# A change to a kernel

A Trainium2 kernel in Tile. Each change is traced through the code before it is run; then its result is given, and at the end why.

## The inputs

From the reference program:

~~~python
kernel_name = 'mk_decoder_postln_d1_seqx_r4_4fc5f6'
~~~

The reference program's inputs, by name, type and shape:

~~~text
x: float32 [2, 512, 1024]
ctx_4096: float32 [2, 1024, 1024]
L0_attn_wq: float32 [4096, 1024]
L0_attn_wk: float32 [1024, 1024]
L0_attn_wv: float32 [1024, 1024]
L0_attn_wo: float32 [1024, 4096]
L0_xattn_x1_scale: float32 [1]
L0_xattn_x1_zp: float32 [1]
L0_xattn_x2_scale: float32 [1]
L0_xattn_x2_zp: float32 [1]
L0_ffn_w_gate: float32 [2752, 1024]
L0_ffn_w_up: float32 [2752, 1024]
L0_ffn_w_down: float32 [1024, 2752]
~~~

## The kernel

This version passes the check below. Parts that the changes do not touch are left out, as marked.

~~~python
from contextlib import ExitStack
import concourse.bass as bass
import concourse.tile as tile
from concourse import mybir
from concourse.bass import ts
from concourse.masks import make_identity
from concourse._compat import with_exitstack
F32 = mybir.dt.float32
BF16 = mybir.dt.bfloat16
I32 = mybir.dt.int32
F32R = mybir.dt.float32r
AF = mybir.ActivationFunctionType
ALU = mybir.AluOpType
AX = mybir.AxisListType
PSUM = bass.MemoryType.PSUM
P = 128
B = 2
N = 512
NT = B * N
D = 1024
KC = D // P
NTT = NT // P
TPB = N // P
NQ = 32
NKV = 8
G = NQ // NKV
M = 1024
INTER = 2752
NCHUNK = INTER // P
REST = INTER - NCHUNK * P
# ... lines 31 to 36 stand in the diff
QMID = 128.0
MASKED = -3.0e38
def inverse_root(nc, pool, ve):
    sd = pool.tile([P, 1], F32, tag="ln_sd", name="ln_sd")
    nc.scalar.activation(sd, ve, AF.Sqrt)
    r0 = pool.tile([P, 1], F32, tag="ln_r0", name="ln_r0")
    nc.vector.reciprocal(r0, sd)
    c = pool.tile([P, 1], F32, tag="ln_c", name="ln_c")
    nc.vector.scalar_tensor_tensor(c, r0, r0, ve, ALU.mult, ALU.mult)
    nc.vector.tensor_scalar(c, c, -0.5, 1.5, ALU.mult, ALU.add)
    r = pool.tile([P, 1], F32, tag="ln_r", name="ln_r")
    nc.vector.tensor_tensor(r, r0, c, ALU.mult)
    return r
def layer_norm(nc, pool, x):
    stats = pool.tile([P, 2, 6], F32, tag="ln_stats", name="ln_stats")
    for h in range(2):
        nc.vector.bn_stats(stats[:, h, :], x[:, ts(h, HALF)])
# ... lines 54 to 56 left out
    nc.vector.tensor_scalar(ve, mv[:, 1:2], LN_EPS, None, ALU.add)
    r = inverse_root(nc, pool, ve)
    nc.vector.tensor_scalar(x, x, mv[:, 0:1], r, ALU.subtract, ALU.mult)
def strassen_right(nc, pool, x, name):
    b11, b12, b21, b22 = (x[:, ts(k, KH), ts(n, NH)] for k in range(2) for n in range(2))
    t = pool.tile([P, 3, KH, NH], F32, tag="t", name=name)
    t1, t2, t4 = (t[:, k] for k in range(3))
    nc.vector.tensor_tensor(t1, b12, b11, ALU.subtract)
    nc.vector.tensor_tensor(t2, b22, t1, ALU.subtract)
    nc.vector.tensor_tensor(b12, b22, b12, ALU.subtract)
    nc.vector.tensor_tensor(t4, b21, t2, ALU.subtract)
    return b11, b21, b22, t4, t1, t2, b12
def strassen_left(nc, pool, w, name):
    a11, a12, a21, a22 = (w[:, h, ts(k, KH)] for h in range(2) for k in range(2))
    s = pool.tile([P, 3, KH, P], F32, tag="s", name=name)
    s1, s2, s4 = (s[:, k] for k in range(3))
    nc.vector.tensor_tensor(s1, a21, a22, ALU.add)
    nc.vector.tensor_tensor(s2, s1, a11, ALU.subtract)
    nc.vector.tensor_tensor(a21, a11, a21, ALU.subtract)
    nc.vector.tensor_tensor(s4, a12, s2, ALU.subtract)
    return a11, a12, s4, a22, s1, s2, a21
def strassen(nc, psum, work, left, right, outs, name):
    c11, c12, c21, c22 = outs
    def product(ps, k, start):
        for c in range(KH):
            nc.tensor.matmul(ps, left[k - 1][:, c, :], right[k - 1][:, c, :],
                             start=start and c == 0, stop=c == KH - 1, skip_group_check=True)
    one, two = (psum.tile([P, NH], F32, tag="p", name=f"prod{h}_{name}") for h in range(2))
    p1, u2, u3 = (work.tile([P, NH], F32, tag=f"st{k}", name=f"st{k}_{name}", bufs=1) for k in range(3))
    product(one, 1, True)
    nc.scalar.copy(p1, one)
    yield
    product(two, 6, True)
    nc.vector.tensor_tensor(u2, two, p1, ALU.add)
    yield
    product(one, 2, False)
    nc.scalar.copy(c11, one)
    yield
    product(two, 7, False)
    nc.vector.tensor_tensor(u3, two, p1, ALU.add)
    yield
    three = psum.tile([P, NH], F32, tag="p", name=f"prod2_{name}")
    product(three, 5, True)
    nc.vector.tensor_tensor(c22, three, u3, ALU.add)
    yield
    product(two, 4, False)
    nc.vector.tensor_tensor(c21, two, p1, ALU.add)
    yield
    product(three, 3, False)
    nc.vector.tensor_tensor(c12, three, u2, ALU.add)
    yield
# ... lines 108 to 128 stand in the diff
        kvpool = ctx.enter_context(tc.tile_pool(name="a_kv", bufs=2))
        work = ctx.enter_context(tc.tile_pool(name="a_work", bufs=2))
# ... lines 131 to 142 stand in the diff
            _, g, j = order[n]
            w = wpool.tile([P, 2, KC, P], F32, tag="w", name=f"w_{n}")
            for h in range(2):
                src = (wv_d if h else wk_d)[g] if j == 0 else wq_d[g * G + 2 * (j - 1) + h]
                nc.sync.dma_start(out=w[:, h], in_=src)
            weights[n] = w
# ... lines 149 to 177 stand in the diff
            for c in range(KC):
                for h in range(2):
                    nc.tensor.matmul(ps[h], weights[0][:, h, c], x0[:, c], start=c == 0, stop=c == KC - 1)
            for h in range(2):
                nc.scalar.copy(outs[h], ps[h])
            load_weight(2)
            prepare(1)
            right[0] = strassen_right(nc, tpool, x0, "t_0")
        def project(n):
            b, g, j = order[n]
            if j == 0:
                c1 = kT[b, g] = kvpool.tile([P, N], F32, tag="kT", name=f"kT_{n}")
                c2 = vT[b, g] = kvpool.tile([P, N], F32, tag="vT", name=f"vT_{n}", bufs=1)
            else:
                c1, c2 = (qpool.tile([P, N], F32, tag="qT", name=f"qT_{n}_{h}") for h in range(2))
                qT[b, g, 2 * j - 2], qT[b, g, 2 * j - 1] = c1, c2
            if n == 0:
                project_first((c1, c2))
                yield
                return
            outs = c1[:, :NH], c1[:, NH:], c2[:, :NH], c2[:, NH:]
            for k, _ in enumerate(strassen(nc, ps_p, work, lefts.pop(n), right[b], outs, n)):
                if k == 0:
                    prepare(n + 1)
                elif k == 5:
                    load_weight(n + 2)
                yield
        def transpose_v(b, g):
            ps = ps_t.tile([P, TPB, P], F32, tag="t", name=f"vtr_{b}_{g}")
            for i in range(TPB):
                nc.tensor.transpose(ps[:, i, :], vT[b, g][:, ts(i, P)], ident)
            v[b, g] = kvpool.tile([P, TPB, P], F32, tag="v", name=f"v_{b}_{g}")
            nc.scalar.copy(v[b, g], ps)
# ... lines 211 to 217 left out
        def scores(b, g, i):
# ... lines 219 to 222 left out
            for h in range(G):
                nc.tensor.matmul(
                    ps[:, h, :width], qT[b, g, h][:, ts(i, P)], kT[b, g][:, lo : lo + width],
# ... lines 226 to 231 left out
            nc.vector.copy_predicated(
                s, mask_i.unsqueeze(1).to_broadcast([P, G, P]), ps[:, :, width - P : width]
            )
            top = work.tile([P, G], F32, tag="top", name=f"top_{b}_{g}_{i}")
            nc.vector.tensor_reduce(top, s, AX.X, ALU.max)
            nc.vector.tensor_scalar(top, top, -QSCALE, None, ALU.mult)
            total = work.tile([P, G], F32, tag="total", name=f"total_{b}_{g}_{i}")
            for h in range(G):
# ... lines 240 to 243 left out
            inv = work.tile([P, G], F32, tag="inv", name=f"inv_{b}_{g}_{i}")
            nc.vector.reciprocal(inv, total)
            nc.vector.tensor_tensor(s, s, inv.unsqueeze(2).to_broadcast([P, G, P]), ALU.mult)
            return s
        def transpose_p(b, g, i, s):
            ps = ps_t.tile([P, G, P], F32, tag="t", name=f"pt_{b}_{g}_{i}")
            for h in range(G):
                nc.tensor.transpose(ps[:, h, :], s[:, h, :], ident)
            cur = work.tile([P, G, P], F32, tag="cur", name=f"cur_{b}_{g}_{i}", bufs=1)
            if i == 0:
                nc.vector.tensor_copy(cur, ps)
                return cur, None
            prev = work.tile([P, G, P], F32, tag="prev", name=f"prev_{b}_{g}_{i}", bufs=1)
# ... lines 257 to 302 stand in the diff
        for k in range(4):
            nc.sync.dma_start(out=par[:, k : k + 1], in_=sc_d[k].partition_broadcast(P))
        self.inv = inv = one.tile([P, 4], F32, tag="inv", name="inv")
        nc.vector.reciprocal(inv[:, 0:1], par[:, 0:1])
        nc.vector.reciprocal(inv[:, 2:3], par[:, 2:3])
        self.s12 = one.tile([P, 1], F32, tag="s12", name="s12")
        nc.vector.tensor_tensor(self.s12, par[:, 0:1], par[:, 2:3], ALU.mult)
        self.c12 = c12 = one.tile([P, 2], F32, tag="c12", name="c12")
        for k in range(2):
            nc.vector.tensor_scalar(c12[:, k : k + 1], par[:, 2 * k + 1 : 2 * k + 2], -1.0, QMID, ALU.mult, ALU.add)
        self.kcc = one.tile([P, 1], F32, tag="kcc", name="kcc")
        nc.vector.scalar_tensor_tensor(self.kcc, c12[:, 0:1], float(M), c12[:, 1:2], ALU.mult, ALU.mult)
        self.down = one.tile([P, 1], F32, tag="down", name="down")
        nc.vector.memset(self.down, -(RND + QMID))
        self.a2, self.base = {}, {}
    def quantise(self, src, k, tmp, out, total=None):
        nc, inv, par = self.nc, self.inv, self.par
        nc.vector.tensor_scalar(tmp, src, inv[:, 2 * k : 2 * k + 1], par[:, 2 * k + 1 : 2 * k + 2], ALU.mult, ALU.add)
        nc.vector.tensor_scalar(tmp, tmp, 0.0, 255.0, ALU.max, ALU.min)
        nc.vector.tensor_scalar(tmp, tmp, RND, None, ALU.add)
        nc.scalar.activation(out, tmp, AF.Identity, bias=self.down, accum_out=total)
    def context(self, b):
        nc = self.nc
        one, raw, work, ps_p = self.pools
        a2 = self.a2[b] = []
        for c in range(KC):
            r = raw.tile([P, D], F32, tag="raw", name=f"raw_{b}_{c}")
            nc.sync.dma_start(out=r, in_=self.ctx_d[b, ts(c, P), :])
            a = one.tile([P, D], BF16, tag=f"a2_{c}", name=f"a2_{b}_{c}")
            self.quantise(r, 1, r, a)
            a2.append(a)
            yield
        base = self.base[b] = one.tile([P, D], F32, tag="base", name=f"base_{b}")
        for e in range(2):
            ps = ps_p.tile([P, HALF], F32, tag="p", name=f"cs_{b}_{e}")
            for c in range(KC):
# ... lines 339 to 348 stand in the diff
            tmp = raw.tile([P, D], F32, tag="raw", name=f"tmp_{t}")
            a1 = work.tile([P, D], BF16, tag="a1", name=f"a1_{t}", bufs=1)
            rows = work.tile([P, 1], F32, tag="rows", name=f"rows_{t}")
            self.quantise(x, 0, tmp, a1, rows)
            nc.vector.tensor_tensor(rows, rows, self.c12[:, 1:2], ALU.mult)
            yield
            a1T = work.tile([P, KC, P], BF16, tag="a1T", name=f"a1T_{t}", bufs=1)
            ps = ps_p.tile([P, KC, P], BF16, tag="p", name=f"q_{t}")
            for c in range(KC):
                nc.tensor.transpose(ps[:, c, :], a1[:, ts(c, P)], self.ident_bf)
            nc.scalar.copy(a1T, ps)
            yield
            for e in range(2):
                half = ts(e, HALF)
                ps = ps_p.tile([P, HALF], F32, tag="p", name=f"m_{t}_{e}")
                for c in range(KC):
                    nc.tensor.matmul(ps, a1T[:, c, :], a2[c][:, half], start=c == 0, stop=c == KC - 1)
                nc.vector.scalar_tensor_tensor(tmp[:, half], ps, rows, base[:, half], ALU.add, ALU.add)
                nc.vector.scalar_tensor_tensor(x[:, half], tmp[:, half], self.s12, x[:, half], ALU.mult, ALU.add)
            layer_norm(nc, work, x)
            yield
            for e in range(2):
                ps = ps_p.tile([P, KC // 2, P], F32, tag="p", name=f"x2_{t}_{e}")
# ... lines 372 to 390 stand in the diff
        def load_factors(u):
            m = units[u][1]
            w = wbig.tile([P, 7, KH, P], F32, tag="wbig", name=f"wgu_{u}")
            if m == NCHUNK:
                rest = w.rearrange("p a c i -> p (a c) i")[:, :KC]
                nc.sync.dma_start(out=rest, in_=rest_d)
                return rest
            nc.sync.dma_start(out=w[:, 0:2], in_=wgu_d[m, :, 0].rearrange("p (j c) i -> p j c i", j=2))
            nc.sync.dma_start(out=w[:, 2], in_=wgu_d[m, :, 1, KH:])
# ... lines 400 to 411 stand in the diff
            rows = P if m < NCHUNK else REST
            if rows < P:
                nc.gpsimd.memset(w[rows:], 0.0)
            nc.sync.dma_start(out=w[:rows], in_=wd_d[m * P : m * P + rows, :])
        def split(u):
            hi, lo = (wdp.tile([P, D], F32R, tag=tag, name=f"{tag}_{u}") for tag in ("hi", "lo"))
            nc.scalar.copy(hi, raw[u])
            nc.vector.tensor_tensor(lo, raw[u], hi.bitcast(F32), ALU.subtract)
            halves[u] = (hi, lo)
        def activate(u, g, up, h, g_to=None):
            n = g.shape[-1]
            if u not in acts:
                acts[u] = inter.tile([P, N], F32R, tag="act", name=f"act_{u}")
            act = acts[u] if h is None else acts[u][:, ts(h, NH)]
            a = work.tile([P, N], F32, tag="a", name=f"sg_{u}_{h}")[:, :n]
            nc.scalar.activation(a, g, AF.Sigmoid, scale=1.0 / 128.0)
            if g_to is None:
# ... lines 429 to 433 left out
            a = work.tile([P, N], F32, tag="a", name=f"mag_{u}_{h}")[:, :n]
            r = work.tile([P, N], F32, tag="r", name=f"rnd_{u}_{h}", bufs=1)[:, :n]
            nc.scalar.activation(a, g, AF.Abs)
            nc.scalar.activation(g, g, AF.Sign)
            nc.vector.tensor_scalar(r, a, RND, RND, ALU.add, ALU.subtract)
            nc.vector.tensor_tensor(a, r, a, ALU.is_gt)
            nc.vector.tensor_tensor(r, r, a, ALU.subtract)
            nc.vector.tensor_tensor(act, r, g, ALU.mult)
        def gate_up_tiles(u, h=None):
            n = N if h is None else NH
            return [work.tile([P, N], F32, tag=tag, name=f"{tag}_{u}_{h}")[:, :n] for tag in ("g", "u")]
        def rest_unit(u, b, h=None):
            n, cols = (N, slice(None)) if h is None else (NH, ts(h, NH))
            g, up = gate_up_tiles(u, h)
            nc.gpsimd.memset(g[REST:], 0.0)
            nc.gpsimd.memset(up[REST:], 0.0)
            ps = ps_gu.tile([P, N], F32, tag="p", name=f"rest_{u}_{h}")[:, :n]
            for c in range(KC):
                nc.tensor.matmul(ps, left[u][:, c], x2T[b][:, c, cols], start=c == 0, stop=c == KC - 1)
            nc.scalar.copy(g[:REST], ps[:REST])
            nc.scalar.copy(up[:REST], ps[REST:])
            activate(u, g, up, h)
        def whole_unit(u, b, h):
            pg, pu = (ps_gu.tile([P, NH], F32, tag="p", name=f"whole{k}_{u}_{h}") for k in range(2))
            for ps, w in zip((pg, pu), left[u]):
                for c in range(KC):
# ... lines 460 to 475 stand in the diff
                nc.vector.tensor_copy(acc[t][:, ts(e, HALF)], ps)
            else:
                nc.vector.tensor_tensor(acc[t][:, ts(e, HALF)], ps, acc[t][:, ts(e, HALF)], ALU.add)
# ... lines 479 to 485 stand in the diff
            nc.scalar.activation(y, y, AF.Sign)
            nc.vector.tensor_scalar(r, a, 128.0, RND, ALU.min, ALU.add)
            nc.vector.scalar_tensor_tensor(a, r, RND, a, ALU.subtract, ALU.is_gt)
            nc.vector.scalar_tensor_tensor(r, r, RND, a, ALU.subtract, ALU.subtract)
            nc.vector.tensor_tensor(r, r, y, ALU.mult)
            total = work.tile([P, 1], F32, tag="total", name=f"total_{t}")
            nc.vector.scalar_tensor_tensor(x, r, 127.0, x, ALU.min, ALU.add, accum_out=total)
            mean = work.tile([P, 1], F32, tag="mean", name=f"mean_{t}")
            nc.vector.tensor_scalar(mean, total, -1.0 / D, None, ALU.mult)
            nc.scalar.activation(y, x, AF.Square, bias=mean, accum_out=total)
            ve = work.tile([P, 1], F32, tag="ve", name=f"ve_{t}")
            nc.vector.tensor_scalar(ve, total, 1.0 / D, LN_EPS, ALU.mult, ALU.add)
            rs = inverse_root(nc, work, ve)
            shift = work.tile([P, 1], F32, tag="shift", name=f"shift_{t}")
            nc.vector.tensor_tensor(shift, mean, rs, ALU.mult)
            nc.scalar.activation(x, x, AF.Identity, bias=shift, scale=rs)
            nc.sync.dma_start(out=out[ts(t, P), :], in_=x)
        left[0] = load_factors(0)
        right, todo = {}, []
        for u, (b, m) in enumerate(units[:split_at]):
            load_down(u)
            if u + 1 < split_at:
                left[u + 1] = load_factors(u + 1)
            else:
                load_tail()
            if m == 0:
                right[b] = strassen_right(nc, tpool, x2T[b], f"t2_{b}")
            if m == NCHUNK:
                rest_unit(u, b)
            else:
                g, up = gate_up_tiles(u)
# ... lines 517 to 564 stand in the diff
    nc.vector.tensor_copy(ident_bf, ident)
    ones_bf = const.tile([P, P], BF16, tag="ones_bf", name="ones_bf")
    nc.gpsimd.memset(ones_bf, 1.0)
    ones = const.tile([P, P], F32, tag="ones", name="ones")
    nc.gpsimd.memset(ones, 1.0)
    mask = const.tile([P, P], F32, tag="mask", name="mask")
    nc.gpsimd.affine_select(
        out=mask, in_=ones, compare_op=ALU.is_ge, fill=0.0, base=0, pattern=[[-1, P]], channel_multiplier=1
    )
    mask_i = const.tile([P, P], I32, tag="mask_i", name="mask_i")
    nc.vector.tensor_copy(mask_i, mask)
    keep_cur = const.tile([P, P], F32, tag="keep_cur", name="keep_cur")
    nc.gpsimd.affine_select(
        out=keep_cur, in_=ones, compare_op=ALU.is_ge, fill=0.0, base=0, pattern=[[1, P]], channel_multiplier=-1
    )
    keep_prev = const.tile([P, P], F32, tag="keep_prev", name="keep_prev")
# ... lines 581 to 589 stand in the diff
        ctx.enter_context(tc.tile_pool(name="b_one", bufs=1)),
        ctx.enter_context(tc.tile_pool(name="b_raw", bufs=1)),
# ... lines 592 to 603 stand in the diff
            w = pool.tile([P, 2, 2, 2, P], F32, tag="w", name=f"raw_{m}_{k}")
            for h in range(2):
                for j in range(2):
                    c = j * KH + k
                    nc.sync.dma_start(out=w[:, h, j], in_=wgu[m, :, h, c : c + 2])
            return w
        ahead = load(*steps[0])
        for n, (m, k) in enumerate(steps):
            w = ahead
            if n + 1 < len(steps):
                ahead = load(*steps[n + 1])
# ... lines 615 to 621 stand in the diff
            nc.vector.tensor_tensor(s3_, a11, a21, ALU.subtract)
            nc.vector.tensor_tensor(s4_, a12, s2_, ALU.subtract)
# ... lines 624 to 645 stand in the diff
    from concourse.bass_utils import run_bass_kernel_spmd
    a = {k: np.asarray(v) for k, v in inputs.items()}
    x = a["x"].reshape(NT, D)
    def heads(w, n):
        return w.reshape(n, P, KC, P).transpose(0, 3, 2, 1)
    gu = np.stack([a["L0_ffn_w_gate"], a["L0_ffn_w_up"]]).reshape(2, INTER, KC, P)
    wgu = gu[:, : NCHUNK * P].reshape(2, NCHUNK, P, KC, P).transpose(1, 4, 0, 3, 2)
    wgu_rest = gu[:, NCHUNK * P :].reshape(2 * REST, KC, P).transpose(2, 1, 0)
    wd = a["L0_ffn_w_down"].T
    arrays = {
        "x": x,
        "xT": x.T,
        "ctx": a["ctx_4096"],
# ... lines 659 to 665 stand in the diff
        "z2": a["L0_xattn_x2_zp"],
        "wgu": wgu,
        "wgu_rest": wgu_rest,
        "wd": wd,
    }
    arrays = {f"in_{k}_dram": np.ascontiguousarray(v) for k, v in arrays.items()}
    nc = bacc.Bacc("TRN2", target_bir_lowering=False, num_devices=1, dynamic_dma_scratch_size=1024)
    args = [
        nc.dram_tensor(k, v.shape, mybir.dt.from_np(v.dtype), kind="ExternalInput").ap()
        for k, v in arrays.items()
    ]
    args.append(nc.dram_tensor("out_dram", (NT, D), F32, kind="ExternalOutput").ap())
    with tile.TileContext(nc) as tc:
        decoder_layer(tc, *args)
    r = run_bass_kernel_spmd(nc, [arrays], core_ids=[0])
    return r.results[0]["out_dram"].reshape(B, N, D)
~~~

## The check

Each version is built for the chip and then run in the instruction-level simulator with its race detector on. The run must end, and the outputs must be finite and agree with the reference within bounds. A version can fail by a data race, a semaphore race, a deadlock, NaN or inf, wrong values, a read of memory that it has not written, or a refusal by the build. The simulator fills memory that was never written with NaN and refuses most reads of bytes that still belong to an earlier tile. Tile gives a tile its slot at its first write; tiles of one tag take their slots in the order in which the code first writes them, while other ready work may be reordered; a deadlock over slots is found when the kernel is built.

## Change 1, to the kernel above

~~~diff
--- before.py
+++ after.py
@@ -31,6 +31,7 @@
 HALF = 512
 KH = KC // 2
 NH = N // 2
+Q4 = D // 4
 LN_EPS = 1e-5
 QSCALE = P ** -0.5
 RND = 8388608.0
@@ -108,21 +109,26 @@
 class Background:
     def __init__(self):
         self.queue = []
-    def add(self, steps):
-        self.queue.append(steps)
-    def step(self, n=1):
-        while n and self.queue:
+    def add(self, steps, share=1):
+        self.queue.append([steps, share, 0])
+    def step(self):
+        while self.queue:
+            item = self.queue[0]
+            item[2] += 1
+            if item[2] % item[1]:
+                return
             try:
-                next(self.queue[0])
-                n -= 1
+                next(item[0])
+                return
             except StopIteration:
                 self.queue.pop(0)
     def drain(self):
         while self.queue:
-            self.step()
-def attention(nc, tc, consts, xres, xbuf, tpool, wbig, ps_p, dram, between):
+            for _ in self.queue.pop(0)[0]:
+                pass
+def attention(nc, tc, consts, xbuf, tpool, ps_p, dram, kept, complete, between):
     ident, mask_i, keep_cur, keep_prev = consts
-    x_d, xT_d, wq_d, wk_d, wv_d, wo_d = dram
+    xT_d, wq_d, wk_d, wv_d = dram
     with ExitStack() as ctx:
         wpool = ctx.enter_context(tc.tile_pool(name="a_w", bufs=2))
         qpool = ctx.enter_context(tc.tile_pool(name="a_q", bufs=8))
@@ -131,12 +137,11 @@
         ps_s = ctx.enter_context(tc.tile_pool(name="ps_s", bufs=1, space=PSUM))
         ps_t = ctx.enter_context(tc.tile_pool(name="ps_t", bufs=1, space=PSUM))
         ps_o = ctx.enter_context(tc.tile_pool(name="ps_o", bufs=1, space=PSUM))
-        ps_y = ctx.enter_context(tc.tile_pool(name="ps_y", bufs=2, space=PSUM))
         groups = [(b, g) for b in range(B) for g in range(NKV)]
         STEPS = 6
         PAIRS = 1 + G // 2
         order = [(b, g, j) for b, g in groups for j in range(PAIRS)]
-        weights, lefts, wos, right = {}, {}, {}, {}
+        weights, lefts, right = {}, {}, {}
         def load_weight(n):
             if n >= len(order):
                 return
@@ -149,29 +154,18 @@
         def prepare(n):
             if n < len(order):
                 lefts[n] = strassen_left(nc, wpool, weights[n], f"s_{n}")
-        def load_wo(m):
-            if m >= len(groups):
-                return
-            g = groups[m][1]
-            w = wbig.tile([P, G, D], F32, tag="wbig", name=f"wo_{m}")
-            nc.sync.dma_start(out=w, in_=wo_d[g * G : (g + 1) * G].rearrange("h p o -> p h o"))
-            wos[m] = w
         def load_x(b):
             xT = xbuf.tile([P, KC, N], F32, tag=f"x{b}", name=f"xT{b}")
             for c in range(KC):
                 if b == 0 and c % 2 == 0:
                     for h, src in enumerate((wk_d, wv_d)):
                         nc.sync.dma_start(out=weights[0][:, h, c : c + 2], in_=src[0][:, c : c + 2])
-                nc.sync.dma_start(out=xT[:, c, :], in_=xT_d[ts(c, P), ts(b, N)])
+                queue = nc.scalar if b == 0 else nc.sync
+                queue.dma_start(out=xT[:, c, :], in_=xT_d[ts(c, P), ts(b, N)])
             return xT
-        def load_res(b):
-            for t in range(b * TPB, (b + 1) * TPB):
-                nc.sync.dma_start(out=xres[t], in_=x_d[ts(t, P), :])
         weights[0] = wpool.tile([P, 2, KC, P], F32, tag="w", name="w_0")
         x0 = load_x(0)
         load_weight(1)
-        load_wo(0)
-        load_res(0)
         qT, kT, vT, v = {}, {}, {}, {}
         def project_first(outs):
             ps = [ps_p.tile([P, N], F32, tag="p", name=f"first{h}") for h in range(2)]
@@ -257,46 +251,119 @@
             nc.vector.tensor_tensor(cur, ps, keep_cur.unsqueeze(1).to_broadcast([P, G, P]), ALU.mult)
             nc.vector.tensor_tensor(prev, ps, keep_prev.unsqueeze(1).to_broadcast([P, G, P]), ALU.mult)
             return cur, prev
+        outputs = {}
         def weigh(b, g, i, cur, prev):
             ps = ps_o.tile([P, G, P], F32, tag="o", name=f"o_{b}_{g}_{i}")
             nc.tensor.matmul(ps, v[b, g][:, i, :], cur, start=True, stop=prev is None)
             if prev is not None:
                 nc.tensor.matmul(ps, v[b, g][:, i - 1, :], prev, start=False, stop=True)
-            oT = work.tile([P, G, P], F32, tag="oT", name=f"oT_{b}_{g}_{i}")
-            nc.scalar.copy(oT, ps)
-            return oT
-        def output(m, t, oT):
-            for e in range(2):
-                ps = ps_y.tile([P, HALF], F32, tag="y", name=f"y_{m}_{t}_{e}")
-                for h in range(G):
-                    nc.tensor.matmul(ps, oT[:, h, :], wos[m][:, h, ts(e, HALF)], start=h == 0, stop=h == G - 1)
-                nc.vector.tensor_tensor(xres[t][:, ts(e, HALF)], ps, xres[t][:, ts(e, HALF)], ALU.add)
+            if i == 0:
+                outputs[b, g] = work.tile([P, 4, 2, NH], F32, tag="oT", name=f"oT_{b}_{g}")
+            half, place = divmod(i, 2)
+            nc.scalar.copy(outputs[b, g][:, ts(half, 2), :, ts(place, P)], ps.rearrange("p (k j) t -> p k j t", k=2))
+        def keep(b, g):
+            o = outputs[b, g]
+            a11, a12, a21, a22 = (o[:, k] for k in range(4))
+            t = work.tile([P, 3, 2, NH], F32, tag="oS", name=f"oS_{b}_{g}", bufs=1)
+            s4, s1, s2 = (t[:, k] for k in range(3))
+            nc.vector.tensor_tensor(s1, a21, a22, ALU.add)
+            nc.vector.tensor_tensor(s2, s1, a11, ALU.subtract)
+            nc.vector.tensor_tensor(a21, a11, a21, ALU.subtract)
+            nc.vector.tensor_tensor(s4, a12, s2, ALU.subtract)
+            to = kept[b]
+            for k, src in ((slice(0, 2), o[:, 0:2]), (slice(3, 4), o[:, 3:4]), (slice(4, 6), t[:, 1:3]),
+                           (slice(6, 7), o[:, 2:3]), (slice(2, 3), t[:, 0:1])):
+                nc.sync.dma_start(out=to[:, k, g], in_=src)
         for _ in pieces(0):
             pass
-        pending = None
         for m, (b, g) in enumerate(groups):
             if m + 1 == NKV:
                 x1 = load_x(1)
-                load_res(1)
                 right[1] = strassen_right(nc, tpool, x1, "t_1")
             rest = pieces(m + 1) if m + 1 < len(groups) else iter(())
             for i in range(TPB):
                 s = scores(b, g, i)
-                for _ in range(2):
+                for _ in range(4):
                     next(rest, None)
-                if pending is not None:
-                    output(*pending)
+                between(b, g, i)
                 cur, prev = transpose_p(b, g, i, s)
-                for _ in range(STEPS - 2 if i < TPB - 1 else STEPS * TPB):
+                between(b, g, i)
+                for _ in range(STEPS - 4 if i < TPB - 1 else STEPS * TPB):
                     next(rest, None)
-                pending = (m, b * TPB + i, weigh(b, g, i, cur, prev))
-                if i == 1:
-                    load_wo(m + 1)
+                weigh(b, g, i, cur, prev)
                 between(b, g, i)
-        output(*pending)
+            keep(b, g)
+            if g == NKV - 1:
+                complete.add(b)
+def project_out(nc, b, xres, spaces, psum, kept, complete, wo_d, sums, x_d):
+    respool, stream, work = spaces
+    LAST = NKV // 2 - 1
+    steps = [(q, k, s) for q in range(2) for k in (1, 6, 2, 7, 5, 4, 3) for s in range(LAST + 1)]
+    steps[:8] = [(0, k, s) for k in (1, 6) for s in range(LAST)] + [(0, k, LAST) for k in (1, 6)]
+    loaded = {}
+    def load(n):
+        if n >= len(steps):
+            return
+        q, k, s = steps[n]
+        left = stream.tile([P, 2, 2, P], F32, tag="left", name=f"ol_{b}_{n}")
+        nc.sync.dma_start(out=left, in_=kept[:, k - 1, ts(s, 2), :, ts(q, P)])
+        right = stream.tile([P, 2, 2, HALF], F32, tag="right", name=f"or_{b}_{n}")
+        src = wo_d[(0, 2, 3)[k - 1]] if k <= 3 else sums[:, k - 4]
+        nc.sync.dma_start(out=right, in_=src[:, ts(s, 2)])
+        loaded[n] = left, right
+    load(0)
+    yield
+    x = respool.tile([P, TPB, D], F32, tag="xres", name=f"xres{b}")
+    for i in range(TPB):
+        nc.sync.dma_start(out=x[:, i], in_=x_d[ts(b * TPB + i, P), :])
+        xres[b * TPB + i] = x[:, i]
+    for n, (q, k, s) in enumerate(steps):
+        while n + 1 < len(steps) and steps[n + 1][2] == LAST and b not in complete:
+            yield
+        load(n + 1)
+        left, right = loaded.pop(n)
+        if s == 0:
+            if k in (1, 6, 5):
+                ps = psum.tile([P, HALF], F32, tag="p", name=f"y_{b}_{n}")
+                if k == 1:
+                    one = ps
+                    p1, u2, u3 = (work.tile([P, HALF], F32, tag=f"y{j}", name=f"y{j}_{b}_{n}") for j in range(3))
+                elif k == 6:
+                    two = ps
+                else:
+                    three = ps
+        ps = one if k in (1, 2) else three if k in (5, 3) else two
+        for c in range(4):
+            nc.tensor.matmul(
+                ps, left[:, c // 2, c % 2], right[:, c // 2, c % 2],
+                start=k in (1, 6, 5) and s == 0 and c == 0, stop=s == LAST and c == 3,
+                skip_group_check=True,
+            )
+        if s == LAST:
+            c11, c12, c21, c22 = (x[:, 2 * h + q, ts(e, HALF)] for h in range(2) for e in range(2))
+            add = lambda out, in0, in1: nc.vector.tensor_tensor(out, in0, in1, ALU.add)
+            if k == 1:
+                nc.scalar.copy(p1, one)
+            elif k == 6:
+                add(u2, two, p1)
+            elif k == 2:
+                add(c11, one, c11)
+            elif k == 7:
+                add(u3, two, p1)
+            elif k == 5:
+                add(u3, three, u3)
+                add(c22, u3, c22)
+            elif k == 4:
+                add(p1, two, p1)
+                add(c21, p1, c21)
+            else:
+                add(u2, three, u2)
+                add(c12, u2, c12)
+                complete.add((b, q))
+        yield
 class Cross:
-    def __init__(self, nc, consts, pools, xres, ctx_d, sc_d):
-        self.nc, self.pools, self.xres, self.ctx_d = nc, pools, xres, ctx_d
+    def __init__(self, nc, consts, pools, xres, ctx_d, sc_d, spill):
+        self.nc, self.pools, self.xres, self.ctx_d, self.spill = nc, pools, xres, ctx_d, spill
         self.ident, self.ident_bf, self.ones_bf = consts
         one = pools[0]
         self.par = par = one.tile([P, 4], F32, tag="par", name="par")
@@ -339,10 +406,12 @@
                 nc.tensor.matmul(ps, self.ones_bf, a2[c][:, ts(e, HALF)], start=c == 0, stop=c == KC - 1)
             nc.vector.tensor_scalar(base[:, ts(e, HALF)], ps, self.c12[:, 0:1], self.kcc, ALU.mult, ALU.add)
         yield
-    def tokens(self, b, x2T):
+    def tokens(self, b, x2T, complete):
         nc, a2, base = self.nc, self.a2[b], self.base[b]
         one, raw, work, ps_p = self.pools
-        for i in range(TPB):
+        for i in (0, 2, 1, 3):
+            while (b, i % 2) not in complete:
+                yield
             t = b * TPB + i
             x = self.xres[t]
             layer_norm(nc, work, x)
@@ -372,19 +441,22 @@
                 for c in range(KC // 2):
                     nc.tensor.transpose(ps[:, c, :], x[:, ts(e * (KC // 2) + c, P)], self.ident)
                 nc.scalar.copy(x2T[:, ts(e, KC // 2), ts(i, P)], ps)
+            if t in self.spill:
+                nc.sync.dma_start(out=self.spill[t], in_=x)
             yield
-def feed_forward(nc, tc, xres, x2T, tpool, wbig, gate_up, wd_d, pools, out, between):
+def feed_forward(nc, tc, xres, spill, x2T, tpool, gate_up, wd_d, pools, out, between):
     wgu_d, rest_d, sums = gate_up
-    raw_pool, ps_p = pools[1], pools[3]
+    raw_pool = pools[1]
     with ExitStack() as ctx:
         accp = ctx.enter_context(tc.tile_pool(name="c_acc", bufs=1))
         work = ctx.enter_context(tc.tile_pool(name="c_work", bufs=2))
-        inter = ctx.enter_context(tc.tile_pool(name="c_inter", bufs=6))
-        wdp = ctx.enter_context(tc.tile_pool(name="c_wd", bufs=4))
+        inter = ctx.enter_context(tc.tile_pool(name="c_inter", bufs=5))
+        wdp = ctx.enter_context(tc.tile_pool(name="c_wd", bufs=3))
+        wbig = ctx.enter_context(tc.tile_pool(name="c_gu", bufs=2))
         ps_gu = ctx.enter_context(tc.tile_pool(name="ps_gu", bufs=4, space=PSUM))
         ps_d = ctx.enter_context(tc.tile_pool(name="ps_d", bufs=2, space=PSUM))
         PER = NCHUNK + 1
-        TAIL = 3
+        TAIL = 2
         units = [(b, m) for b in range(B) for m in range(PER)]
         split_at = len(units) - TAIL
         acc, left, raw, halves, acts = {}, {}, {}, {}, {}
@@ -400,12 +472,11 @@
             nc.sync.dma_start(out=w[:, 3:7], in_=sums[m])
             return [w[:, k] for k in (0, 1, 6, 2, 3, 4, 5)]
         def load_tail():
-            w = [wbig.tile([P, 7 * KH, P], F32, tag="wbig", name=f"wtail{k}") for k in range(2)]
-            for k in range(2):
-                nc.sync.dma_start(out=w[k][:, : 2 * KC], in_=wgu_d[NCHUNK - 2 + k].rearrange("p h c i -> p (h c) i"))
-                left[split_at + k] = w[k][:, :KC], w[k][:, KC : 2 * KC]
-            left[split_at + 2] = w[0][:, 2 * KC : 3 * KC]
-            nc.sync.dma_start(out=left[split_at + 2], in_=rest_d)
+            u = split_at
+            w = wbig.tile([P, 2 * KC, P], F32, tag="wbig", name="wtail")
+            nc.sync.dma_start(out=w, in_=wgu_d[NCHUNK - 1].rearrange("p h c i -> p (h c) i"))
+            left[u] = w[:, :KC], w[:, KC:]
+            left[u + 1] = load_factors(u + 1)
         def load_down(u):
             m = units[u][1]
             w = raw[u] = wdp.tile([P, D], F32, tag="wd", name=f"wd_{u}", bufs=1)
@@ -460,16 +531,13 @@
                     nc.tensor.matmul(ps, w[:, c], x2T[b][:, c, ts(h, NH)], start=c == 0, stop=c == KC - 1)
             g, _ = gate_up_tiles(u, h)
             activate(u, pg, pu, h, g)
-        def products(ps, us, i, e, start, stop):
-            parts = [(acts[v], half) for v in us for half in halves[v]]
-            for k, (act, half) in enumerate(parts):
-                nc.tensor.matmul(ps, act[:, ts(i, P)], half[:, ts(e, HALF)], start=start and k == 0,
-                                 stop=stop and k == len(parts) - 1)
         def down(us, i, e):
             b, m = units[us[0]]
             t = b * TPB + i
             ps = ps_d.tile([P, HALF], F32, tag="d", name=f"d_{us[0]}_{i}_{e}")
-            products(ps, us, i, e, True, True)
+            parts = [(acts[v], half) for v in us for half in halves[v]]
+            for k, (act, half) in enumerate(parts):
+                nc.tensor.matmul(ps, act[:, ts(i, P)], half[:, ts(e, HALF)], start=k == 0, stop=k == len(parts) - 1)
             if m == 0:
                 if e == 0:
                     acc[t] = accp.tile([P, D], F32, tag=f"acc{i}", name=f"acc{t}")
@@ -479,7 +547,12 @@
             if us[-1] % PER == NCHUNK and e == 1:
                 finish(t)
         def finish(t):
-            y, x = acc[t], xres[t]
+            y = acc[t]
+            if t in spill:
+                x = work.tile([P, D], F32, tag="fin_x", name=f"fin_x_{t}", bufs=1)
+                nc.sync.dma_start(out=x, in_=spill[t])
+            else:
+                x = xres[t]
             a = wdp.tile([P, D], F32, tag="wd", name=f"fin_{t}", bufs=1)
             r = raw_pool.tile([P, D], F32, tag="raw", name=f"fin_r_{t}")
             nc.scalar.activation(a, y, AF.Abs, scale=128.0)
@@ -517,48 +590,38 @@
                 outs = g[:, :NH], g[:, NH:], up[:, :NH], up[:, NH:]
                 for k, _ in enumerate(strassen(nc, ps_gu, work, left.pop(u), right[b], outs, u)):
                     if k == (0 if m == 0 else 3):
-                        n = len(todo) if m % 2 or m == 0 else len(todo) // 2
-                        for args in todo[:n]:
+                        for args in todo:
                             down(*args)
-                        todo = todo[n:]
-                    if k in (1, 5):
-                        between()
+                        todo = []
+                    between(k)
                 activate(u, g, up, None)
             split(u)
             if m % 2:
-                assert not todo or m == NCHUNK
-                todo += [((u - 1, u), i, e) for i in range(TPB) for e in range(2)]
-        last = range(split_at - 1, len(units))
+                assert not todo
+                todo = [((u - 1, u), i, e) for i in range(TPB) for e in range(2)]
         for h in range(2):
             where = [(i, e) for i in range(h * TPB // 2, (h + 1) * TPB // 2) for e in range(2)]
-            ps = {}
             for u in range(split_at, len(units)):
                 if h == 0:
                     load_down(u)
                 if u == len(units) - 1:
-                    for k, (i, e) in enumerate(where):
-                        pool, tag = (ps_d, "d") if k < 2 else (ps_p, "p")
-                        ps[i, e] = pool.tile([P, HALF], F32, tag=tag, name=f"d_{h}_{k}")
-                        products(ps[i, e], last[:2], i, e, True, False)
                     rest_unit(u, 1, h)
                 else:
                     whole_unit(u, 1, h)
-                    if u == split_at and h == 0:
-                        for args in todo:
-                            down(*args)
+                    for args in todo:
+                        down(*args)
+                    todo = []
                 if h == 0:
                     split(u)
             for i, e in where:
-                products(ps[i, e], last[2:], i, e, False, True)
-                a = acc[TPB + i][:, ts(e, HALF)]
-                nc.vector.tensor_tensor(a, ps[i, e], a, ALU.add)
-                if e == 1:
-                    finish(TPB + i)
+                down((split_at, split_at + 1), i, e)
 @with_exitstack
 def decoder_layer(ctx, tc, x, xT, ctx_kv, wq, wk, wv, wo, s1, z1, s2, z2, wgu, wgu_rest, wd, out):
     nc = tc.nc
     const = ctx.enter_context(tc.tile_pool(name="const", bufs=1))
     resid = ctx.enter_context(tc.tile_pool(name="resid", bufs=1))
+    stream = ctx.enter_context(tc.tile_pool(name="stream", bufs=2))
+    y_work = ctx.enter_context(tc.tile_pool(name="y_work", bufs=1))
     ident = const.tile([P, P], F32, tag="ident", name="ident")
     make_identity(nc, ident)
     ident_bf = const.tile([P, P], BF16, tag="ident_bf", name="ident_bf")
@@ -581,9 +644,8 @@
     nc.gpsimd.affine_select(
         out=keep_prev, in_=ones, compare_op=ALU.is_gt, fill=0.0, base=0, pattern=[[-1, P]], channel_multiplier=1
     )
-    xres = [resid.tile([P, D], F32, tag=f"xres{t}", name=f"xres{t}") for t in range(NTT)]
+    xres = {}
     xbuf = ctx.enter_context(tc.tile_pool(name="xbuf", bufs=1))
-    wbig = ctx.enter_context(tc.tile_pool(name="wbig", bufs=2))
     tpool = ctx.enter_context(tc.tile_pool(name="tpool", bufs=1))
     scratch = ctx.enter_context(tc.tile_pool(name="scratch", bufs=1, space=bass.MemoryType.DRAM))
     pools = (
@@ -592,12 +654,37 @@
         ctx.enter_context(tc.tile_pool(name="b_work", bufs=2)),
         ctx.enter_context(tc.tile_pool(name="ps_p", bufs=2, space=PSUM)),
     )
-    cross = Cross(nc, (ident, ident_bf, ones_bf), pools, xres, ctx_kv, (s1, z1, s2, z2))
-    behind, ahead = Background(), Background()
-    x2T, sums = {}, []
+    spill = {t: scratch.tile([P, D], F32, tag=f"spill{t}", name=f"spill{t}") for t in range(TPB)}
+    kept = [scratch.tile([P, 7, NKV, 2, NH], F32, tag=f"kept{b}", name=f"kept{b}") for b in range(B)]
+    cross = Cross(nc, (ident, ident_bf, ones_bf), pools, xres, ctx_kv, (s1, z1, s2, z2), spill)
+    behind, aside, ahead = Background(), Background(), Background()
+    x2T, sums, complete = {}, [], set()
+    wo_sums = scratch.tile([P, 4, NKV, 2, HALF], F32, tag="wo_sums", name="wo_sums")
+    def output(b, psum):
+        return project_out(nc, b, xres, (resid, stream, y_work), psum, kept[b], complete, wo, wo_sums, x)
     def cross_tokens(b):
         x2T[b] = xbuf.tile([P, KC, N], F32, tag=f"x{b}", name=f"x2T{b}")
-        yield from cross.tokens(b, x2T[b])
+        yield from cross.tokens(b, x2T[b], complete)
+    def sum_output_weights(pool):
+        steps = [(g, j, q) for g in range(NKV) for j in range(2) for q in range(2)]
+        def load(g, j, q):
+            w = pool.tile([P, 4, Q4], F32, tag="w", name=f"wo_{g}_{j}_{q}")
+            nc.sync.dma_start(out=w, in_=wo[:, :, g, j, ts(q, Q4)].rearrange("k p e -> p k e"))
+            return w
+        ahead = load(*steps[0])
+        for n, (g, j, q) in enumerate(steps):
+            w = ahead
+            if n + 1 < len(steps):
+                ahead = load(*steps[n + 1])
+            b11, b12, b21, b22 = (w[:, k] for k in range(4))
+            t = pool.tile([P, 4, Q4], F32, tag="s", name=f"wo_sum_{g}_{j}_{q}")
+            t4, t1, t2, t3 = (t[:, k] for k in range(4))
+            nc.vector.tensor_tensor(t1, b12, b11, ALU.subtract)
+            nc.vector.tensor_tensor(t2, b22, t1, ALU.subtract)
+            nc.vector.tensor_tensor(t3, b22, b12, ALU.subtract)
+            nc.vector.tensor_tensor(t4, b21, t2, ALU.subtract)
+            nc.sync.dma_start(out=wo_sums[:, :, g, j, ts(q, Q4)], in_=t)
+            yield
     def sum_weights(pool):
         steps = [(m, k) for m in range(NCHUNK) for k in range(0, KH, 2)]
         def load(m, k):
@@ -615,7 +702,7 @@
             if k == 0:
                 sums.append(scratch.tile([P, 4, KH, P], F32, tag=f"sums{m}", name=f"sums{m}"))
             a11, a12, a21, a22 = (w[:, h, j] for h in range(2) for j in range(2))
-            s = pool.tile([P, 4, 2, P], F32, tag="s", name=f"sum_{m}_{k}", bufs=1)
+            s = pool.tile([P, 4, 2, P], F32, tag="s", name=f"sum_{m}_{k}")
             s1_, s2_, s3_, s4_ = (s[:, q] for q in range(4))
             nc.vector.tensor_tensor(s1_, a21, a22, ALU.add)
             nc.vector.tensor_tensor(s2_, s1_, a11, ALU.subtract)
@@ -624,22 +711,36 @@
             nc.sync.dma_start(out=sums[m][:, :, k : k + 2], in_=s)
             yield
     def in_attention(b, g, i):
-        if (b, g, i) == (0, 2, 0):
-            behind.add(cross.context(0))
-        if (b, g, i) == (1, 0, 1):
-            behind.add(cross_tokens(0))
-            behind.add(cross.context(1))
+        calls[0] += 1
+        if (b, g, i) == (0, 2, 0) and calls[0] % 3 == 1:
+            behind.add(cross.context(0), 3)
+        if (b, g, i) == (1, 0, 1) and calls[0] % 3 == 1:
+            behind.add(output(0, ps_y))
+            behind.add(output(1, pools[3]))
+            aside.add(cross_tokens(0))
         behind.step()
-        if g or i:
+        if calls[0] % 3 == 0:
+            aside.step()
+        if calls[0] % 3 == 0 and (b or g or i):
             ahead.step()
-    with tc.tile_pool(name="s_prep", bufs=2) as prep:
+            if b:
+                ahead.step()
+    calls = [0]
+    with tc.tile_pool(name="s_prep", bufs=2) as prep, tc.tile_pool(name="ps_y", bufs=2, space=PSUM) as ps_y:
+        ahead.add(sum_output_weights(prep))
         ahead.add(sum_weights(prep))
-        attention(nc, tc, (ident, mask_i, keep_cur, keep_prev), xres, xbuf, tpool, wbig, pools[3],
-                  (x, xT, wq, wk, wv, wo), in_attention)
-        behind.drain()
+        attention(nc, tc, (ident, mask_i, keep_cur, keep_prev), xbuf, tpool, pools[3],
+                  (xT, wq, wk, wv), kept, complete, in_attention)
+        aside.drain()
         ahead.drain()
-    behind.add(cross_tokens(1))
-    feed_forward(nc, tc, xres, x2T, tpool, wbig, (wgu, wgu_rest, sums), wd, pools, out, behind.step)
+    def in_feed_forward(k):
+        if k in (1, 5):
+            aside.step()
+        elif k != 3:
+            behind.step()
+    aside.add(cross.context(1))
+    aside.add(cross_tokens(1))
+    feed_forward(nc, tc, xres, spill, x2T, tpool, (wgu, wgu_rest, sums), wd, pools, out, in_feed_forward)
 def kernel(**inputs):
     import numpy as np
     import concourse.bacc as bacc
@@ -659,7 +760,7 @@
         "wq": heads(a["L0_attn_wq"], NQ),
         "wk": heads(a["L0_attn_wk"], NKV),
         "wv": heads(a["L0_attn_wv"], NKV),
-        "wo": a["L0_attn_wo"].T.reshape(NQ, P, D),
+        "wo": a["L0_attn_wo"].T.reshape(NKV, 2, 2, P, 2, HALF).transpose(1, 4, 3, 0, 2, 5).reshape(4, P, NKV, 2, HALF),
         "s1": a["L0_xattn_x1_scale"],
         "z1": a["L0_xattn_x1_zp"],
         "s2": a["L0_xattn_x2_scale"],
~~~

### Trace

1. Hunks in order.
- `Q4 = 256` is added.
- `Background` gains `share`; `drain` now runs each generator to its end.
- `attention` loses `xres`, `wbig` and `ps_y`. `load_wo`, `load_res` and `output` go. The `xT` loads for b=0 move to the scalar queue.
- `weigh` collects `oT` as [P,4,2,256]. `keep` writes seven left factors to DRAM `kept[b]`, one slice per group g.
- `between` is called three times per i.
- `project_out` is new: pools `resid`, `stream`, `y_work`, a PSUM pool argument with tag "p", and reads of `kept`, `wo_d`, `sums`, `x_d`.
- `Cross` gains `spill`, the token order (0, 2, 1, 3), and a spin on `complete`.
- `feed_forward`: `inter` 5, `wdp` 3, own `wbig`, `TAIL` 2, simpler tail, `finish` reads `spill`.
- `decoder_layer`: scratch tiles, `sum_output_weights`, three `Background` queues, `ps_y` opened round attention.
- `sum_weights`: tag "s" loses `bufs=1`. The host relayouts `wo`.

2. Algebra of `keep`. The slices of `to` receive a11,a12 at 0:2, a22 at 3, s1,s2 at 4:6, the rewritten a21 at 6 and s4 at 2. This is the order that `strassen_left` returns: a11, a12, s4, a22, s1, s2, a21. The tile `t` holds s4, s1, s2, so `t[:, 1:3]` and `t[:, 0:1]` match. `outputs` is filled by `half, place = divmod(i, 2)`: i=0..3 give (0,0),(0,1),(1,0),(1,1), and all 4×2×256 columns are written. It closes there.

3. Right factors. `strassen_right` returns b11, b21, b22, t4, t1, t2, b22−b12. In `project_out`, k=1,2,3 read `wo_d[(0, 2, 3)[k - 1]]`, and k=4..7 read `sums[:, k - 4]`, stored as t4, t1, t2, t3. The orders agree. The 32 loads of `sum_output_weights` need [P,4,256] from `wo` of shape (4,P,8,2,512), and the rearrange "k p e -> p k e" fits.

4. PSUM in attention. Does `ps_y` outside still fit? Two banks of `ps_y` are moved out of `attention`, not added; the other pools keep their counts. `ps_y` ends before `feed_forward`, where 4 + 2 + 2 (`ps_p`) make 8 banks.

5. Which PSUM pool does each output use? `behind.add(output(0, ps_y))` gives batch 0 its own pool, and `behind.add(output(1, pools[3]))` gives batch 1 `ps_p`. `attention` receives the same `pools[3]` as `ps_p`, and `project` runs `strassen(nc, ps_p, ...)` there with tag "p", as does `project_out` with `psum.tile([P, HALF], F32, tag="p", ...)`. Two slots are shared. So it matters when batch 1 starts.

6. Counting the calls of `behind.step()`. `context(0)` joins at (0,2,0) with share 3 and has 8 + 1 = 9 yields, so about 30 calls empty it. From (0,2,0) up to (1,0,1) there are 25 values of i and 75 calls, so it is gone. At the first call of (1,0,1), call 1 of a new count, both outputs are queued with share 1.

`steps` has 2×7×4 = 56 entries; `steps[:8]` is replaced by 6 + 2 entries, so the length holds. Output 0 waits nowhere: `b not in complete` is false, since `complete.add(0)` ran after (0,7). Call 1 does `load(0)` and yields. Calls 2 to 57 do n=0..55. Call 58 gets StopIteration, pops, loops and runs the next item: output 1 does its `load(0)`.

7. Where call 58 falls. Three calls per i give offset (58−1)//3 = 19, so position 1 + 19 = 20, which is (1,5,0), its first call. Call 59, the second call of (1,5,0), runs n=0 of output 1: `steps[1]` is (0,1,1), not LAST, so no spin. It loads step 1, creates `one` in `ps_p` and writes four matmuls into it. Call 60 runs n=1, call 61 n=2, and call 62, in (1,5,1), runs n=3 with k=6, s=0: `two` takes its place as the second `ps_p` tile. Call 64 would run n=5, but `steps[6][2] == LAST` and 1 is not in `complete`, so it yields until `complete.add(b)` after `keep(1, 7)`.

8. Does attention still need `ps_p` then? `rest = pieces(m + 1)`: during (1,5) the projections of (1,6) run, and during (1,6) those of (1,7). The body of `pieces` is left out, but (1,7) has to be projected after the batch-1 start: `scores(1, 7, i)` reads `qT` and `kT` of that group, which only `project` makes, and `strassen` opens `one, two` and `three` in tag "p". These come later in the code than `one` of output 1, so they get slots after it.

9. Can output 1 give its slots back? `one` is last used by k=2's `add(c11, one, c11)` and `two` by k=4's. Both lie behind n=6 and n=7, whose left operand is loaded from `kept[:, k - 1, ts(3, 2)]`, groups 6 and 7. Those loads are written after `keep(1, 7)`, and read what its DMAs store. `keep(1, 7)` needs `outputs[1, 7]`, which needs `scores(1, 7, i)`, which needs the projections of (1,7), which need a `ps_p` slot. The circle is closed: slot → last product of output 1 → kept group 7 → projection of group 7 → slot. Reordering ready work does not help, because first writes of one tag follow code order.

10. Could the projection take its slots before output 1 does? Group (1,7)'s `prod` tiles are created during (1,6) at the earliest, whereas output 1's `one` is first written at call 59 in (1,5,0) and `two` at call 62. Both slots are held by then. Even one held slot would stop `strassen`, since p1's pair `one` and `two` are both live across its yields.

11. A second fault on the same cause. Call 60 at (1,5,0) calls `load(2)`, s=2, which reads `kept[1]` groups 4 and 5. `keep(1, 5)` is written only after i=3 of that group. The guard tests only LAST steps, so group 5 would be read before any write to it. That would show only in a run, after the build.

12. The remaining places. `aside.drain()` on `cross_tokens(0)` spins on (0,0) and (0,1); output 0 adds (0,1) by call 57 of 93, so it ends. In `feed_forward` output 1 has 3 `behind` steps per whole unit (k = 0, 2, 4) over some 20 units of each batch; enough for its 50 remaining steps before the tokens need it. `spill` of t=0..3 is stored after the x2T transposes and read in `finish`. Space cannot be totalled from the printed lines.

13. Weighing. The slot cycle is certain on every schedule and is found when the kernel is built. The early read of group 5 would come later, in simulation. A space refusal remains an open, smaller possibility. The forecast is a deadlock over `ps_p` slots.

Verdict before the run: it deadlocks (chance of passing: 4 in 100).

### Result

The version deadlocked.

~~~text
DeadlockException: Deadlock detected!
Tile xres1_5720 (needed by I-5721, InstDMACopy from kernel.py::318) is waiting for a slot of tag 'xres' of pool 'resid' (bufs=1); all of that tag's slots are held by xres0_3196.
Tile w_46_6069 (needed by I-6070, InstDMACopy from kernel.py::152) is waiting for a slot of tag 'w' of pool 'a_w' (bufs=2); all of that tag's slots are held by w_44_5748, w_45_5973.
Tile s_45_5993 (needed by I-5994, InstTensorTensor from kernel.py::74) is waiting for a slot of tag 's' of pool 'a_w' (bufs=2); all of that tag's slots are held by s_43_5689, s_44_5840.
Tile m_1_0_5898 (needed by I-5899, InstMatmult from kernel.py::434) is waiting for a slot of tag 'p' of pool 'ps_p' (bufs=2); all of that tag's slots are held by y_1_0_5729, y_1_3_5871.
Tile ps_1_6_1_6213 (needed by I-6214, InstMatmult from kernel.py::218) is waiting for a slot of tag 's' of pool 'ps_s' (bufs=1); all of that tag's slots are held by ps_1_6_0_6126.
Tile or_1_8_6713 (needed by I-6714, InstDMACopy from kernel.py::312) is waiting for a slot of tag 'right' of pool 'stream' (bufs=2); all of that tag's slots are held by or_1_6_6668, or_1_7_6693.
If the tiles on a line above must be live at the same time, raise bufs= for their tag or give some of them another tag.
  line 779, in kernel: with tile.TileContext(nc) as tc:
~~~

## Trying a fix

Steps 5 to 9 found it: `y_1_0` and `y_1_3` hold both 'p' slots of `ps_p`, stalling `m_1_0`; `xres1` behind `xres0` closes a further circle through it. Queuing output 1 after attention cures both circles and step 11's early read; `ps_y` would leave `xres1` and that read.

~~~diff
--- before.py
+++ after.py
@@ -717,5 +717,4 @@
         if (b, g, i) == (1, 0, 1) and calls[0] % 3 == 1:
             behind.add(output(0, ps_y))
-            behind.add(output(1, pools[3]))
             aside.add(cross_tokens(0))
         behind.step()
@@ -739,4 +738,5 @@
         elif k != 3:
             behind.step()
+    behind.add(output(1, pools[3]))
     aside.add(cross.context(1))
     aside.add(cross_tokens(1))
~~~

Output 1 now starts after `aside.drain()` and `keep(1, 7)`, so `xres0` and all of `kept[1]` are ready. Four `behind` steps per whole unit finish its 56 products in unit 14; `aside` then needs eight steps, so `x2T[1]` is written by unit 18, before unit 22 reads it. `one` and `two` are freed without any later 'p' tile. Space and faults hidden so far remain the risk, but look smaller than the cure. Chance of passing: 85 in 100.

The patched version passed the check.

The run confirms the build and simulated results, not the unit counts; the patched version was not run on a chip. The patch cures the fault for the check. It gives up output 1's overlap with attention. The guard still tests only LAST steps, to mend if output 1 starts earlier. "56 products" are 14, in 56 steps. "without any later 'p' tile" fails for `two`: k=5 writes `three` first, and the operands of k=4 need the `stream` slots that k=5's products free; `three` can take the slot that `one` left. Under `ps_y`, `xres1` would wait, without that circle.

## Why change 1 failed

The check states the rule: first writes of one tag follow code order, so once all slots of a tag are held, its next tile waits, and every later tile of the tag waits behind it. If the last use of each holder needs one of those waiting tiles, no slot is ever freed. Before the change, `output` took its accumulators from `ps_y`, a pool of its own, and ended them without a yield, and each token's `xres` tile had its own tag, so neither circle could form.

On a chip. The build stops while the instructions are being ordered, so no program exists and nothing reaches a chip.

The trace in hindsight. The forecast was right, reached by half the cause. Steps 5 to 9 decided it: output 1 holds both `ps_p` slots, and the ring through group 7 is real. The ring through `xres0` was missed: the last use of `y_1_0` adds into `xres1`, which waits for `xres0`, and the batch-0 tokens that still use `xres0` need `m_1_0`, which waits for a 'p' slot. Step 12 passed the batch-0 tokens with "so it ends".

Step 10, "Even one held slot would stop `strassen`", is false: `one` can be freed after k=2 without a second slot. The numbers of `w_44`, `s_44` and `y_1_3` place the first write of projection 43's `one` between `y_1_0` and `y_1_3`, yet it no longer holds a slot. Step 12, "3 `behind` steps per whole unit (k = 0, 2, 4)": seven yields give four, k = 6 too. Its "50 remaining steps" are 51, n = 5 to 55.

Step 11's early read of group 5 is not run; the patched version starts output 1 after `keep(1, 7)`. Step 8 leaned on the unseen `pieces`.

To carry over. When a background generator keeps tiles of a shared tag across yields, list everything that their last uses need, including a single-slot destination tile and what its present holder needs. Check that nothing on the list waits for a later tile of the same tag while all of that tag's slots are held.
